# A change to a kernel

A Trainium2 kernel in raw Bass for eight cores. Each change is traced through the code before it is run; then its result is given, and at the end why.

## The inputs

From the reference program:

~~~python
kernel_name = 'mk_adj_preln_d4_adj_r2_ec4d1a'
~~~

The reference program's inputs, by name, type and shape, before any split over the cores:

~~~text
x: float32 [8, 1024, 128]
adj: int32 [8, 1024, 1024]
nodemask: float32 [8, 1024]
L0_gnn_weight: float32 [3, 128, 128]
L0_gnn_w_ih: float32 [384, 128]
L0_gnn_w_hh: float32 [384, 128]
L0_gnn_b_ih: float32 [384]
L0_gnn_b_hh: float32 [384]
L1_gnn_Wq: float32 [128, 128]
L1_gnn_Wk: float32 [128, 128]
L1_gnn_Wv: float32 [128, 128]
L1_gnn_Wo: float32 [128, 128]
L1_gnn_bo: float32 [128]
L2_gnn_W: float32 [128, 128]
L2_gnn_a: float32 [256, 1]
L3_gnn_W: float32 [128, 128]
L3_gnn_a: float32 [256, 1]
~~~

## The kernel

This version passes the check below. Parts that the changes do not touch are left out, as marked.

~~~python
from contextlib import ExitStack
from itertools import zip_longest
import concourse.bass as bass
from concourse import mybir
F32, BF16, F16, I32 = mybir.dt.float32, mybir.dt.bfloat16, mybir.dt.float16, mybir.dt.int32
ACT = mybir.ActivationFunctionType
ALU = mybir.AluOpType
P = 128
G, N, D = 8, 1024, 128
T = N // P
HALF = N // 2
TH = T // 2
LAYERS = 3
HEADS, HD = 8, 16
PAIRS = HEADS // 2
SLOT = 32
PARTS = 3
Q_BLOCKS = (0, 0, 1)
K_BLOCKS = (1, 0, 0)
ROWS = HD * len(Q_BLOCKS)
TOPS = 2
GROUP = P // 2
REST = HD * 2 * (PAIRS - 1)
# ... lines 24 to 26 left out
LAG = T // 2
UNIT_STEPS = T * PAIRS + LAG
AHEAD = 3
SLOPE = 0.2
EPS = 1e-5
NO_EDGE = -float(2 ** 100)
# ... lines 33 to 45 left out
PROBS = 16
OW = 132
GRU_COLS = {"ident": P, "wih_t": 3 * D, "w0_t": LAYERS * D, "whh_t": 3 * D, "bih": 3, "bhh": 3}
LATE_COLS = {"gat_wt": 2 * D, "gat_a": 4, "gat_arep": 4 * P, "wq": P + REST, "wk": P + REST, "wv": D, "wo": D,
             "wo_last": 2 * D, "bo": D, "slot_sum": P, "row_parts": 3}
def columns_of(tile, widths):
    at = 0
# ... lines 53 to 55 left out
def build(nc, x, adj, adj_t, nodemask, gru_pack, late_pack, gat_w, out):
    with ExitStack() as ctx:
        def sb(name, shape, dt=F32):
            return ctx.enter_context(nc.sbuf_tensor(name, shape, dt))
# ... lines 60 to 63 left out
        ident_s, wih_s, w0t_s, whh_s, bih_s, bhh_s = columns_of(gru_s, GRU_COLS)
        w0t_s = w0t_s.rearrange("p (l d) -> p l d", l=LAYERS)
        gwt_s, ga_s, garep_s, wq_s, wk_s, wv_s, wo_s, wo_last_s, bo_s, slotsum_s, rowparts_s = columns_of(late_s, LATE_COLS)
# ... lines 67 to 74 left out
        identb_s = sb("identb_s", [P, P], BF16)
        minus_s = sb("minus_s", [PARTS, P], BF16)
        alone_col = sb("alone_col", [P, T], BF16)
        alone_row = sb("alone_row", [1, N], BF16)
        top_parts = sb("top_parts", [P, T, PARTS], BF16)
        top_row = sb("top_row", [PARTS, N], BF16)
        mask_s = sb("mask_s", [P, T])
# ... lines 82 to 87 stand in the diff
        top_units = sb("top_units", [TOPS, N], F16)
        rowsq = sb("rowsq", [P, 2])
        bound = sb("bound", [P, 2])
        grow = sb("grow", [P, 2])
        product = sb("product", [P, 1])
        shrink = sb("shrink", [P, 1])
        hsum = sb("hsum", [P, 2])
        vsum = sb("vsum", [1, HEADS, HD])
        vrest = sb("vrest", [1, HEADS, HD])
        vparts = sb("vparts", [1, PARTS, HEADS, SLOT], BF16)
        vsum_rows = sb("vsum_rows", [PARTS, HEADS, SLOT], BF16)
# ... lines 99 to 104 stand in the diff
        hT = sb("hT", [P, N])
        stats = sb("stats", [P, T, 6])
        mv = sb("mv", [P, T, 2])
        rstd = sb("rstd", [P, T])
        var = sb("var", [P, T])
        minus_half = sb("minus_half", [P, T])
        h_parts = sb("h_parts", [P, 2, N], F16)
        work = sb("work", [P, PROBS, HALF])
        q_rows = sb("q_rows", [P, PAIRS, N], F16)
        k_rows = sb("k_rows", [P, PAIRS, N], F16)
        qp = sb("qp", [P, 2, N], F16)
        kp = sb("kp", [P, 2, N], F16)
        vp = sb("vp", [P, T, HEADS, SLOT])
        rowmax = sb("rowmax", [P, PAIRS, 2 * T])
# ... lines 119 to 123 left out
        first_hi = stage[:, 5, :].bitcast(F16).rearrange("p (i n) -> p i n", i=4)
# ... lines 125 to 131 left out
        psum = ctx.enter_context(nc.psum_tensor("banks", [P, 8, HALF], F32))
        halves = (slice(0, HALF), slice(HALF, N))
        quarters = (slice(0, HALF // 2), slice(HALF // 2, HALF))
        def two_banks(k):
            return psum[:, k:k + 2, :].rearrange("p a b -> p (a b)")
        workn = work[:, :, :].rearrange("p (a b) n -> p a (b n)", b=2)
# ... lines 138 to 144 left out
        f1row = qp[:, :, :].rearrange("p a n -> p (a n)").bitcast(F32)
        qmask_s, kmask_s, kunit_s = (rowparts_s[:, i:i + 1] for i in range(3))
        w_rows = {0: wq_s, 1: wk_s}
        gy, gp = work[:, 0:YBUFS, :], work[:, YBUFS:YBUFS + GBUFS, :]
        gup, gexp = work[:, 12:14, :], work[:, 14:16, :]
# ... lines 150 to 153 left out
        last_sums, spread = 7, (4, 5, 6, 7)
        def score_bank(u):
            return (4, 7)[u % 2] if u < T else (4, 7, 5, 6)[u % 4]
        def sums(k, half):
            b = (bank_b, bank_a)[half][k][0]
            return psum[:, b:b + 2, 0:2 * OW].rearrange("p b (t c) -> p b t c", c=OW)
# ... lines 160 to 166 stand in the diff
                 "hs_ready hnat_ready hi_ready lo_ready agg_ready aggT_ready hn_ready r_ready "
# ... lines 168 to 174 stand in the diff
                 "gpv_step gout_ready elu_out result_ready mask_in divided ctx_in rcp_ready spread_ready last_divided wo_ready gfold_ready").split()
        S = {n: sem(n) for n in names}
        stage_in = [sem(f"stage_in{k}") for k in range(STAGES)]
        stage_used = [sem(f"stage_used{k}") for k in range(STAGES)]
        max_in = [sem(f"max_in{u}") for u in range(UNITS)]
        def row_uses(unit):
            hp, half = divmod(unit, 2)
            return [("row", unit, hp, half * TH + i, a) for i in range(TH) for a in range(2)]
        lead_uses = row_uses(0) + [("max", 0)] + row_uses(1)[:AHEAD]
        step_uses = row_uses(1)[AHEAD:]
        for unit in range(2, UNITS):
            rows = row_uses(unit)
            step_uses += rows[:1] + [("max", unit - 1)] + rows[1:]
        step_uses += [("max", UNITS - 1)] + [("sum", hp) for hp in range(PAIRS - 1)]
        slot_order = lead_uses + step_uses + [("sum", PAIRS - 1), ("wo",)]
        slot_at = {u: n for n, u in enumerate(slot_order)}
        def slot_bank(n):
            return 2 * (n % 2)
        def streams(step):
            at = [(half, *divmod(step - half * LAG, T)) for half in range(2)]
            return [(half, hp, kt) for half, hp, kt in at if step >= half * LAG and hp < PAIRS]
        jobs = [(step, half, hp, kt, a) for step in range(UNIT_STEPS) for a in (0, 1) for half, hp, kt in streams(step)]
# ... lines 197 to 203 stand in the diff
        ROW_LOADS = 2 * (len(Q_BLOCKS) + len(K_BLOCKS))
        def rows_of(eng, keys, part):
            blocks, src, dst = ((Q_BLOCKS, qp, q_rows), (K_BLOCKS, kp, k_rows))[keys]
            eng.wait_ge(S[("part1_ready", "part2_ready")[part]], 2 * (keys + 1))
            for n, p in enumerate(blocks):
                if p == part:
                    for a in range(2):
                        eng.dma_start(dst[a * GROUP + n * HD:a * GROUP + (n + 1) * HD, 1:PAIRS, :],
                                      src[a * REST // 2:(a + 1) * REST // 2, part, :]).then_inc(S["rows_in"], 16)
        @block.sync
        def _(sp):
            sp.dma_start(xs[:, :, :], x).then_inc(x_in, 16)
            for dst, src in gru_loads:
                sp.dma_start(dst, src).then_inc(gru_in, 16)
            for n in range(2 * T):
                k, t = n % STAGES, n % T
                if n == T:
                    for dst, src in late_loads:
                        sp.dma_start(dst, src).then_inc(late_in, 16)
                if n >= STAGES:
# ... lines 224 to 229 stand in the diff
                    sp.dma_start(k_rows[a * GROUP + ROWS:a * GROUP + ROWS + TOPS, hp, :], top_units[:, :]).then_inc(S["units_in"], 16)
            def contexts(hp):
                sp.wait_ge(S["divided"], hp + 1)
                for j in range(4):
                    row = (2 * hp + j % 2) * HD
                    sp.dma_start(ctx_all[row:row + HD, halves[j // 2]], ctxn[SLOT * j:SLOT * j + HD, hp, :]).then_inc(S["ctx_in"], 16)
            def maxima_in(unit):
                hp, half = divmod(unit, 2)
                sp.wait_ge(S["maxrow_ready"], unit + 1)
                for a in range(2):
                    row = a * GROUP + ROWS
                    sp.dma_start(q_rows[row:row + TOPS, hp, halves[half]],
                                 maxrow[a * TOPS * TH:(a + 1) * TOPS * TH, unit % 2, :]).then_inc(max_in[unit], 16)
            for p in range(2):
                for keys in range(2):
                    rows_of(sp, keys, p)
            maxima_in(0)
            sp.wait_ge(S["vsum_cut"], PARTS + 1)
            sp.dma_start(vsum_rows[:, :, :], vparts[:, :, :, :]).then_inc(S["vsum_in"], 16)
# ... lines 249 to 252 left out
            for h in range(2):
                sp.wait_ge(S["result_ready"], h + 1)
                sp.dma_start(out[:, h * TH:(h + 1) * TH, :],
                             result[:, halves[h]].rearrange("p (t d) -> p t d", t=TH)).then_inc(stored, 16)
            sp.wait_ge(stored, 2 * 16)
        @block.gpsimd
        def _(pool):
# ... lines 260 to 266 left out
            pool.memset(qp[:, 0, 0:HALF], 1.0).then_inc(filled_s, 1)
            pool.memset(minus_half[:], -0.5).then_inc(filled_s, 1)
            pool.memset(vp[:, :, :, :], 0.0).then_inc(filled_s, 1)
            pool.wait_ge(filled_s, 3)
            pool.memset(vp[:, :, :, HD:HD + 1], 1.0).then_inc(filled_s, 1)
            pool.memset(wh[:, :, D:OW], 1.0).then_inc(filled_s, 1)
# ... lines 273 to 276 left out
            pool.memset(ones_b[:], 1.0).then_inc(filled_s, 1)
            pool.memset(all_but_one[:], 1.0 - N).then_inc(filled_s, 1)
# ... lines 279 to 282 left out
            pool.memset(vparts[:, 0, :, HD:HD + 1], float(N)).then_inc(filled_s, 1)
            pool.memset(hsum[:], 0.0).then_inc(filled_s, 1)
            pool.wait_ge(filled_s, FILLS)
            for n in range(T, 2 * T):
                k, t = n % STAGES, n % T
                pool.wait_ge(stage_in[k], 16 * (n // STAGES + 1))
                pool.tensor_scalar(noedge_t[:, t, :], stage[:, k, :], 0.0, NO_EDGE, ALU.is_le, ALU.mult
                                   ).then_inc(noedge_t_ready, 1)
# ... lines 291 to 295 left out
            pool.tensor_scalar(product[:], grow[:, 0:1], grow[:, 1:2], HD ** 0.5, ALU.mult, ALU.mult).then_inc(S["product_ready"], 1)
            deviations(0, 1)
            pool.wait_ge(S["vsum_saved"], 1)
            first, second, third = (vparts[:, p, :, 0:HD] for p in range(PARTS))
            pool.tensor_copy(first, vsum[:]).then_inc(S["vsum_cut"], 1)
            pool.wait_ge(S["vsum_cut"], 1)
            pool.tensor_tensor(vrest[:], vsum[:], first, ALU.subtract).then_inc(S["vsum_cut"], 1)
            pool.wait_ge(S["vsum_cut"], 2)
            pool.tensor_copy(second, vrest[:]).then_inc(S["vsum_cut"], 1)
            pool.wait_ge(S["vsum_cut"], 3)
            pool.tensor_tensor(third, vrest[:], second, ALU.subtract).then_inc(S["vsum_cut"], 1)
# ... lines 307 to 313 left out
        def _(dve):
# ... lines 315 to 330 left out
            def normalise_steps(h, summed=False):
# ... lines 332 to 350 left out
                for t in ts:
                    v.tensor_scalar(xn[:, t, :], xs[:, t, :], mv[:, t, 0:1], rstd[:, t:t + 1],
                                    ALU.subtract, ALU.mult).then_inc(S["norm_ready"], 1)
# ... lines 354 to 360 left out
            for h in range(2):
                dve.wait_ge(S["norm_ready"], TH * (h + 1))
                v.tensor_scalar(hs[:, halves[h]], flat(xn, h), 0.0, H_SCALE, ALU.max, ALU.mult).then_inc(S["hs_ready"], 1)
            dve.wait_ge(gru_in, 16 * len(gru_loads))
            v.tensor_tensor(brz_s[:], bih_s[:], bhh_s[:], ALU.add).then_inc(consts_ready, 1)
            dve.wait_ge(consts_ready, 1)
            v.tensor_scalar(nbz_s[:], brz_s[:, 1:2], -1.0, None, ALU.mult).then_inc(consts_ready, 1)
            for t in range(T):
                dve.wait_ge(stage_in[t], 16)
                v.tensor_scalar(edge01[:, t, :], stage[:, t, :], 0.0, None, ALU.not_equal).then_inc(edge_ready, 1)
                if t == 0:
                    for h in range(2):
                        dve.wait_ge(S["hi_ready"], h + 1)
                        v.tensor_tensor(h_lo[:, halves[h]], hs[:, halves[h]], h_hi[:, halves[h]], ALU.subtract
                                        ).then_inc(S["lo_ready"], 1)
            def no_edges(*ts):
                for t in ts:
                    v.tensor_scalar(noedge[:, t, :], stage[:, t, :], 0.0, NO_EDGE, ALU.is_le, ALU.mult
                                    ).then_inc(stage_used[t], 1)
            no_edges(*range(0, 4))
            v.tensor_copy(identb_s[:], ident_s[:]).then_inc(consts_ready, 1)
            v.tensor_copy(identh_s[:], ident_s[:]).then_inc(consts_ready, 1)
            v.tensor_scalar(minus_ident[:], ident_s[:], -1.0, None, ALU.mult).then_inc(consts_ready, 1)
            for l in range(LAYERS):
                for h in range(2):
                    c = halves[h]
                    if l:
# ... lines 388 to 400 stand in the diff
                    dve.wait_ge(S["hn_ready"], 2 * l + h + 1)
                    link(v.scalar_tensor_tensor(out=tT[:, c], in0=psum[:, h, :], scalar=bhh_s[:, 2:3], in1=rT[:, c],
                                                op0=ALU.add, op1=ALU.mult))
                    dve.wait_ge(S["n_ready"], 2 * l + h + 1)
                    v.tensor_tensor(tT[:, c], psum[:, 2 + h, :], tT[:, c], ALU.add).then_inc(S["t_ready"], 1)
                    dve.wait_ge(S["zT_ready"], 2 * l + h + 1)
                    link(v.tensor_tensor(zhT[:, c], zT[:, c], hT[:, c], ALU.mult))
                    dve.wait_ge(S["nT_ready"], 2 * l + h + 1)
                    dve.wait_ge(S["wT_ready"], 2 * l + h + 1)
                    link(v.tensor_tensor(tT[:, c], nT[:, c], wT[:, c], ALU.mult))
                    v.tensor_tensor(hT[:, c], tT[:, c], zhT[:, c], ALU.add).then_inc(S["h_ready"], 1)
            for h in range(2):
                dve.wait_ge(S["back_ready"], h + 1)
                link(v.tensor_tensor(flat(xs, h), psum[:, h, :], flat(xs, h), ALU.add))
            normalise(0, 1)
            for i, (keys, h, bank) in enumerate(FIRST_ROWS):
                dve.wait_ge(S["first_hi_ready"], i + 1)
                v.scalar_tensor_tensor(out=(q_rows, k_rows)[keys][:, 0, halves[h]], in0=first_hi[:, i, :], scalar=(qmask_s, kmask_s)[keys],
                                       in1=psum[:, bank, :], op0=ALU.mult, op1=ALU.add).then_inc(S["rows0_ready"], 1)
            for t in range(T):
                dve.wait_ge(stage_used[t], 1)
            def empty(use):
                n, kind = slot_at[use], use[0]
                bank = slot_bank(n)
                dve.wait_ge(S["slot_ready"], n + 1)
# ... lines 426 to 440 left out
                elif kind == "sum":
# ... lines 442 to 445 left out
                    v.tensor_tensor(ctxn[:, hp, :], pvs[:, hp, :], rl[:], ALU.mult).then_inc(S["slot_free"], 1)
                    dve.wait_ge(S["slot_free"], n + 1)
                    dve.sem_inc(S["divided"], 1)
            def last_contexts():
                n = slot_at[("sum", PAIRS - 1)]
                hp = PAIRS - 1
                dve.wait_ge(S["slot_ready"], n + 1)
# ... lines 453 to 455 left out
                def divide(i):
                    c = slice(i * P, (i + 1) * P)
                    dve.wait_ge(S["spread_ready"], i + 1)
                    v.tensor_tensor(ctxn[:, hp, c], pvs[:, hp, c], psum[:, spread[i], 0:P], ALU.mult).then_inc(S["last_divided"], 1)
# ... lines 460 to 471 left out
            def cut_maxima(unit):
                hp, half = divmod(unit, 2)
                tops = rowmax[:, hp, :].rearrange("p (a t) -> p a t", a=2)[:, :, half * TH:(half + 1) * TH]
                rest = maxrest[:, unit % 2, :].rearrange("p (a t) -> p a t", a=2)
# ... lines 476 to 479 left out
                v.scalar_tensor_tensor(out=parts[:, :, 1, :], in0=parts[:, :, 0, :], scalar=-TOP_UNIT, in1=rest,
                                       op0=ALU.mult, op1=ALU.add).then_inc(S["maxpart_ready"], 1)
            dve.wait_ge(noedge_t_ready, T)
# ... lines 483 to 497 left out
            for k in range(2):
# ... lines 499 to 501 left out
                def maxima(half):
                    c = slice(half * TH, (half + 1) * TH)
                    part = [top_parts[:, c, p] for p in range(PARTS)]
                    dve.wait_ge(S["rowmax_done"], k * T + (half + 1) * TH)
                    dve.wait_ge(S["fcol_saved"], WH_BANKS * (k + 1))
                    v.tensor_scalar(gm[:, c], mf2[:, c], SLOPE, None, ALU.mult).then_inc(S["small"], 1)
# ... lines 508 to 514 left out
                    v.tensor_tensor(part[2], gx[:, c], part[1], ALU.subtract).then_inc(S["top_ready"], 1)
# ... lines 516 to 564 left out
                for u in range(STEPS):
# ... lines 566 to 572 left out
                    elif u == T + 4:
                        for _ in range(3 if k == 0 else 2):
                            next(first_half, None)
                    elif u in (T + 5, T + 6):
                        next(first_half, None)
                for _ in first_half:
                    pass
                next_norm = normalise_steps(0) if k == 0 else iter(())
                for _ in range(NORM_FIRST):
                    next(next_norm, None)
                for _ in zip_longest(next_norm, epilogue_steps(1)):
                    pass
                if k == 0:
                    normalise(1)
        @block.scalar
        def _(act):
            a = nc.scalar
# ... lines 590 to 597 stand in the diff
            turn_in(0)
            act.wait_ge(wfold_psum, 1)
            for l in range(LAYERS):
                a.copy(wfold_s[:, l, :], psum[:, 4 + l, 0:3 * D]).then_inc(wfold_ready, 1)
            act.wait_ge(consts_ready, 2)
            for l in range(LAYERS):
                if l:
                    for h in range(2):
                        act.wait_ge(S["hnat_ready"], 2 * (l - 1) + h + 1)
                        a.activation(h_hi[:, halves[h]], psum[:, h, :], ACT.Copy, scale=H_SCALE).then_inc(S["hi_ready"], 1)
                for h in range(2):
                    c = halves[h]
                    act.wait_ge(S["agg_ready"], 2 * l + h + 1)
                    a.activation(aggT[:, c], psum[:, 2 + h, :], ACT.Copy, scale=1.0 / H_SCALE).then_inc(S["aggT_ready"], 1)
                    act.wait_ge(S["r_ready"], 2 * l + h + 1)
                    a.activation(rT[:, c], psum[:, 4 + h, :], ACT.Sigmoid, bias=brz_s[:, 0:1]).then_inc(S["rT_ready"], 1)
                    act.wait_ge(S["z_ready"], 2 * l + h + 1)
                    a.activation(zT[:, c], psum[:, 6 + h, :], ACT.Sigmoid, bias=brz_s[:, 1:2]).then_inc(S["zT_ready"], 1)
                    a.activation(wT[:, c], psum[:, 6 + h, :], ACT.Sigmoid, bias=nbz_s[:], scale=-1.0).then_inc(S["wT_ready"], 1)
                    act.wait_ge(S["t_ready"], 2 * l + h + 1)
                    a.activation(nT[:, c], tT[:, c], ACT.Tanh, bias=bih_s[:, 2:3]).then_inc(S["nT_ready"], 1)
            act.wait_ge(S["sumsq_psum"], 1)
            a.activation(bound[:], psum[:, 4, 0:2], ACT.Copy, scale=float(P * 2 ** -20)).then_inc(S["sumsq_saved"], 1)
            act.wait_ge(folded, 1)
            for k in range(2):
                a.activation(warep_s[:, k, 0, :], psum[:, 6 + k, 0:P], ACT.Copy, scale=1.0 - SLOPE).then_inc(S["gfold_ready"], 1)
                a.copy(warep_s[:, k, 1, :], psum[:, 6 + k, P:2 * P]).then_inc(S["gfold_ready"], 1)
                a.activation(gw_s[:, k, D:D + 2], psum[:, 6 + k, 2 * P:2 * P + 2], ACT.Copy, scale=1.0 - SLOPE
                             ).then_inc(S["gfold_ready"], 1)
                a.activation(gw_s[:, k, D + 2:D + 3], psum[:, 6 + k, 2 * P + 1:2 * P + 2], ACT.Copy, scale=SLOPE
                             ).then_inc(S["gfold_ready"], 1)
            act.wait_ge(S["grow_ready"], 1)
            for keys in range(2):
                a.activation(w_rows[keys], w_rows[keys], ACT.Copy, scale=grow[:, keys:keys + 1]).then_inc(S["weights_grown"], 1)
# ... lines 632 to 644 stand in the diff
                if keys:
# ... lines 646 to 659 stand in the diff
                act.wait_ge(S["pv_done"], hp * T + half * LAG + T)
                a.copy(pvs[rows, hp, :], psum[rows, 7, :]).then_inc(S["pair_saved"], 1)
            act.wait_ge(S["shrink_ready"], 1)
            for n, (step, half, hp, kt, _) in enumerate(jobs):
                act.wait_ge(S["score_ready"], n + 1)
                if n >= PROBS:
                    act.wait_ge(S["pv_done"], jobs[n - PROBS][0] + 1)
                a.activation(work[:, n % PROBS, :], psum[:, 4 + n % 3, :], ACT.Exp, scale=shrink[:]).then_inc(S["prob_ready"], 1)
                if step >= 2 and n == first_job[step] + 1:
                    for unit in unit_ends(step - 2):
# ... lines 670 to 672 left out
            a.copy(alone_row[:], psum[0:1, 7, :].bitcast(BF16)).then_inc(S["alone_saved"], 1)
            for k in range(2):
# ... lines 675 to 679 left out
                def columns(b):
                    act.wait_ge(S["wh_psum"], WH_BANKS * k + b + 1)
                    tiles, o = projected(b)
                    a.copy(fcol[:, tiles, :], o[:, :, D:WEXT]).then_inc(S["fcol_saved"], 1)
                def states(b):
                    tiles, o = projected(b)
                    a.copy(wh[:, tiles, 0:D], o[:, :, 0:D]).then_inc(S["wh_ready"], 1)
                for h in range(2):
                    act.wait_ge(S["f1_psum"], 2 * k + h + 1)
                    a.copy(f1row[:, halves[h]], psum[:, f1_bank[h], :]).then_inc(S["f1_ready"], 1)
# ... lines 690 to 729 left out
        def _(pe):
            mm = nc.tensor.matmul
# ... lines 732 to 749 left out
            def natural(l, h):
                pe.wait_ge(S["h_ready"], 2 * (l - 1) + h + 1)
                for t in range(TH):
                    last = nc.tensor.transpose(psum[:, h, t * P:(t + 1) * P],
                                               hT[:, (h * TH + t) * P:(h * TH + t + 1) * P], ident_s[:])
                return last
# ... lines 756 to 768 left out
            def input_gates(l, h):
                c = halves[h]
                pe.wait_ge(S["lo_ready"], 2 * l + h + 1)
                mm(psum[:, h, :], whh_s[:, 2 * D:3 * D], hT[:, c], start=True, stop=True).then_inc(S["hn_ready"], 1)
                pe.wait_ge(S["aggT_ready"], 2 * l + h + 1)
                mm(psum[:, 4 + h, :], wfold_s[:, l, 0:D], aggT[:, c], start=False, stop=True).then_inc(S["r_ready"], 1)
                mm(psum[:, 2 + h, :], wfold_s[:, l, 2 * D:3 * D], aggT[:, c], start=True, stop=True).then_inc(S["n_ready"], 1)
                mm(psum[:, 6 + h, :], wfold_s[:, l, D:2 * D], aggT[:, c], start=False, stop=True).then_inc(S["z_ready"], 1)
            for l in range(LAYERS):
                if l == 0:
                    pe.wait_ge(wfold_ready, LAYERS)
                    for h in range(2):
                        pe.wait_ge(S["hT_ready"], h + 1)
# ... lines 782 to 784 left out
                    rest = (T - 1,)
                else:
                    natural(l, 0).then_inc(S["hnat_ready"], 1)
                    state_gates(0)
                    aggregate(l, tiles_of(0), (0, 1))
                    natural(l, 1).then_inc(S["hnat_ready"], 1)
                    state_gates(1)
                    rest = tiles_of(1)
                for h in range(2):
                    aggregate(l, rest, (h,)).then_inc(S["agg_ready"], 1)
                    input_gates(l, h)
            pe.wait_ge(S["rT_ready"], 2 * (LAYERS - 1) + 1)
# ... lines 797 to 816 stand in the diff
                if before:
                    pe.wait_ge(S["slot_free"], before[-1] + 1)
            def row_half(use, h):
                _, unit, hp, t, a = use
                rows = slice(a * GROUP, a * GROUP + ROWS)
                return mm(psum[:, slot_bank(slot_at[use]) + h, :], q_rows[rows, hp, t * P:(t + 1) * P],
                          k_rows[rows, hp, halves[h]], start=True, stop=True)
            def fill(use):
                n, kind = slot_at[use], use[0]
                bank = slot_bank(n)
                slots_free(n)
                if kind == "row":
                    for h in range(2):
                        last = row_half(use, h)
                elif kind == "max":
                    pe.wait_ge(S["maxpart_ready"], use[1] + 1)
                    last = nc.tensor.transpose(psum[0:2 * TOPS * TH, bank, :].bitcast(F16)[:, 0:P],
                                               maxpart[:, use[1] % 2, :], identh_s[:])
                elif kind == "sum":
                    pe.wait_ge(S["pair_saved"], 2 * use[1] + 2)
                    last = mm(psum[:, bank, :], slotsum_s[:], pvs[:, use[1], :], start=True, stop=True)
                last.then_inc(S["slot_ready"], 1)
            def project():
                rows = (PAIRS - 1) * 2 * HD
                for use in slot_order[-2:]:
                    slots_free(slot_at[use])
                pe.wait_ge(S["ctx_in"], 16 * 4 * (PAIRS - 1))
                for t in range(T):
                    mm(psum[:, t % TH, t // TH * P:(t // TH + 1) * P], ctx_all[0:rows, t * P:(t + 1) * P], wo_s[0:rows, :],
                       start=(t < TH), stop=False, skip_group_check=True)
            def project_last():
                hp = PAIRS - 1
                pe.wait_ge(S["pair_saved"], UNITS)
                for i in range(TH):
                    last = mm(psum[:, last_sums, 4 * i:4 * (i + 1)], pvs[:, hp, i * P:(i + 1) * P], slotsum_s[:, 0:P:SLOT],
                              start=True, stop=True)
                last.then_inc(S["slot_ready"], 1)
                pe.wait_ge(S["rcp_ready"], 1)
                for i in range(TH):
                    mm(psum[:, spread[i], 0:P], rl[:, i * P:(i + 1) * P], ident_s[:],
                       start=True, stop=True).then_inc(S["spread_ready"], 1)
                for i in range(TH):
                    pe.wait_ge(S["last_divided"], i + 1)
                    for h in range(2):
# ... lines 861 to 883 stand in the diff
                ns = range(first_job[step], first_job[step + 1])
                for n in ns:
                    _, half, hp, kt, a = jobs[n]
                    if kt == 0:
# ... lines 888 to 938 stand in the diff
                for turn in range(2):
                    rows = []
                    while todo and not rows:
                        if todo[0][0] == "sum" and step < T * todo[0][1] + LAG + T + 2:
                            break
                        use = todo.pop(0)
                        if use[0] == "row":
                            rows.append(use)
                        else:
                            fill(use)
                            if use[0] == "sum":
# ... lines 950 to 975 stand in the diff
                last = nc.tensor.transpose(psum[0:1, 7, :].bitcast(BF16)[:, t * P:(t + 1) * P], alone_col[:, t:t + 1], identb_s[:])
            last.then_inc(S["alone_psum"], 1)
            keep_warm(WARM_NORM, 4)
            for k in range(2):
                a_banks = bank_a[k]
                def less_rows(bank, rows):
                    return mm(psum[:, bank, :], minus_s[0:rows.shape[0], :], rows, start=False, stop=True, skip_group_check=True)
                def columns_of(f, bank, h):
                    return mm(psum[:, bank, :], warep_s[:, k, f, :], hT[:, halves[h]], start=True, stop=(f == 1), skip_group_check=True)
                def f2_of(h):
                    pe.wait_ge(S["hT_ready"], 2 * (2 + k) + h + 1)
                    columns_of(1, f2_bank[h], h).then_inc(S["f2_ready"], 1)
                def f1_of(h):
                    pe.wait_ge(S["alone_saved"], 1)
                    columns_of(0, f1_bank[h], h)
                    less_rows(f1_bank[h], alone_row[:, halves[h]]).then_inc(S["f1_psum"], 1)
# ... lines 992 to 1013 left out
                def gat_scores(u):
# ... lines 1015 to 1027 left out
                    less_rows(b, top_row[:, halves[half]]).then_inc(S["gscore_ready"], 1)
# ... lines 1029 to 1057 left out
def kernel(x, adj, nodemask, L0_gnn_weight, L0_gnn_w_ih, L0_gnn_w_hh, L0_gnn_b_ih, L0_gnn_b_hh,
# ... lines 1059 to 1062 left out
    def by_row(w):
# ... lines 1064 to 1066 left out
        rest = pairs[:, 1:].transpose(0, 2, 3, 1)
# ... lines 1068 to 1082 left out
    row = np.arange(P)
# ... lines 1084 to 1107 left out
        for core in range(G):
# ... lines 1109 to 1115 left out
~~~

## The check

Each version is built for the chip and then run in the instruction-level simulator with its race detector on. The run must end, and the outputs must be finite and agree with the reference within bounds. A version can fail by a data race, a semaphore race, a deadlock, NaN or inf, wrong values, a read of memory that it has not written, or a refusal by the build. The simulator fills memory that was never written with NaN and refuses most reads of bytes that still belong to an earlier tile.

## Change 1, to the kernel above

~~~diff
--- before.py
+++ after.py
@@ -82,6 +82,7 @@
         ones_s = sb("ones_s", [P, P])
         identh_s = sb("identh_s", [P, P], F16)
         minus_ident = sb("minus_ident", [P, P], F16)
+        minus_lows = sb("minus_lows", [P, P], F16)
         ones_b = sb("ones_b", [P, PARTS], BF16)
         all_but_one = sb("all_but_one", [PARTS, 1])
         lone = sb("lone", [PARTS, N], BF16)
@@ -99,6 +100,7 @@
         edge01 = sb("edge01", [P, T, N], F16)
         noedge = sb("noedge", [P, T, N], BF16)
         noedge_t = sb("noedge_t", [P, T, N], BF16)
+        crossed = sb("crossed", [P, T, HALF], BF16)
         stage = sb("stage", [P, STAGES, N], I32)
         xs = sb("xs", [P, T, D])
         xn = sb("xn", [P, T, D])
@@ -160,7 +162,7 @@
         gru_in, late_in = sem("gru_in"), sem("late_in")
         consts_ready, filled_s, folded, wfold_psum, wfold_ready = (
             sem(n) for n in ("consts_ready", "filled", "folded", "wfold_psum", "wfold_ready"))
-        CONSTS, FILLS = 5, 14
+        CONSTS, FILLS = 6, 14
         edge_ready, noedge_t_ready = sem("edge_ready"), sem("noedge_t_ready")
         x_in, stored = sem("x_in"), sem("stored")
         names = ("chain var_ready rstd_ready norm_ready turned hT_ready "
@@ -168,7 +170,7 @@
                  "n_ready z_ready rT_ready zT_ready wT_ready t_ready nT_ready h_ready back_ready "
                  "rowsq_ready sumsq_psum sumsq_saved bounded grow_ready product_ready shrink_ready weights_grown units_in "
                  "first_ready first_hi_ready rows0_ready proj_ready part1_ready rest_ready part2_ready rows_in maxpart_ready maxrow_ready rowmax_done "
-                 "lone_psum lone_ready vsum_psum vsum_saved vsum_cut vsum_in "
+                 "later_low later_rows hsum_ready crossed_in lone_psum lone_ready vsum_psum vsum_saved vsum_cut vsum_in "
                  "slot_ready slot_free v_psum v_ready score_ready prob_ready pv_done pair_saved "
                  "wh_psum wh_ready f2_ready f1_psum f1_ready fcol_saved alone_ready alone_psum alone_saved "
                  "small less_one top_ready top_psum toprow_ready gscore_ready relu_ready arg_ready gprob_ready "
@@ -197,7 +199,9 @@
         first_job = [sum(1 for j in jobs if j[0] < step) for step in range(UNIT_STEPS + 1)]
         def unit_ends(step):
             return [2 * hp + half for half, hp, kt in streams(step) if kt == T - 1]
-        FIRST_ROWS = ((0, 0, 0), (1, 0, 2), (1, 1, 1), (0, 1, 3))
+        FIRST_ROWS = ((0, 0, 0), (1, 0, 2), (1, 1, 1))
+        LATER_ROWS = 4
+        rest_bank = ((5, 6), (7, 4))
         block = ctx.enter_context(nc.Block())
         gru_loads = [(gru_s[:], gru_pack)]
         late_loads = [(late_s[:], late_pack), (gw_s[:, :, 0:D], gat_w)]
@@ -224,6 +228,10 @@
                     sp.wait_ge(stage_used[k], 1)
                 sp.dma_start(stage[:, k, :], (adj, adj_t)[n // T][t * P:(t + 1) * P, :]).then_inc(stage_in[k], 16)
             sp.dma_start(mask_s[:, :], nodemask).then_inc(S["mask_in"], 16)
+            sp.wait_ge(noedge_t_ready, T)
+            for r in range(2):
+                sp.dma_start(crossed[(1 - r) * GROUP:(2 - r) * GROUP, :, :], noedge_t[r * GROUP:(r + 1) * GROUP, :, HALF:N]
+                             ).then_inc(S["crossed_in"], 16)
             sp.wait_ge(filled_s, FILLS)
             for a in range(2):
                 for hp in range(1, PAIRS):
@@ -388,13 +396,13 @@
                         dve.wait_ge(S["hi_ready"], 2 * l + h + 1)
                         v.scalar_tensor_tensor(out=h_lo[:, c], in0=psum[:, h, :], scalar=H_SCALE, in1=h_hi[:, c],
                                                op0=ALU.mult, op1=ALU.subtract).then_inc(S["lo_ready"], 1)
-                if l:
-                    no_edges(*range(2 + 2 * l, 4 + 2 * l))
                 if l == 1:
+                    no_edges(*range(4, T))
                     dve.wait_ge(late_in, 16 * len(late_loads))
                     for keys in range(2):
                         v.tensor_tensor_reduce(squares[:, keys, :], w_rows[keys], w_rows[keys], 1.0, 0.0, ALU.mult, ALU.add,
                                                rowsq[:, keys:keys + 1]).then_inc(S["rowsq_ready"], 1)
+                    v.tensor_scalar(minus_lows[:], ident_s[:], qmask_s, None, ALU.mult).then_inc(consts_ready, 1)
                 for h in range(2):
                     c = halves[h]
                     dve.wait_ge(S["rT_ready"], 2 * l + h + 1)
@@ -590,8 +598,7 @@
             def turn_in(k, banks=(0, 1), hs=(0, 1)):
                 for h in hs:
                     act.wait_ge(S["turned"], 2 * k + h + 1)
-                    a.activation(hT[:, h * HALF:(h + 1) * HALF], psum[:, banks[h], :], ACT.Relu,
-                                 accum_out=hsum[:, h:h + 1] if k == 1 else None).then_inc(S["hT_ready"], 1)
+                    a.activation(hT[:, h * HALF:(h + 1) * HALF], psum[:, banks[h], :], ACT.Relu).then_inc(S["hT_ready"], 1)
             for h in range(2):
                 act.wait_ge(S["hs_ready"], h + 1)
                 a.copy(h_hi[:, halves[h]], hs[:, halves[h]]).then_inc(S["hi_ready"], 1)
@@ -632,13 +639,13 @@
             act.wait_ge(filled_s, FILLS)
             for h in range(2):
                 act.wait_ge(S["lone_psum"], h + 1)
-                a.activation(lone[:, halves[h]], psum[0:PARTS, 4 + h, :], ACT.Relu, scale=1.0 / NO_EDGE, bias=all_but_one[:]
+                a.activation(lone[:, halves[h]], psum[0:PARTS, 5 - h, :], ACT.Relu, scale=1.0 / NO_EDGE, bias=all_but_one[:]
                              ).then_inc(S["lone_ready"], 1)
             turn_in(1)
             def part(keys, h, p):
                 out = (qp, kp)[keys][0:REST, p, halves[h]]
                 act.wait_ge(S[("proj_ready", "rest_ready")[p]], 2 * keys + h + 1)
-                a.copy(out, psum[0:REST, 4 + 2 * keys + h, :]).then_inc(S[("part1_ready", "part2_ready")[p]], 1)
+                a.copy(out, psum[0:REST, rest_bank[keys][h], :]).then_inc(S[("part1_ready", "part2_ready")[p]], 1)
             act.wait_ge(noedge_t_ready, T)
             for i, (keys, h, bank) in enumerate(FIRST_ROWS):
                 act.wait_ge(S["first_ready"], i + 1)
@@ -646,14 +653,23 @@
                     a.activation(first_hi[:, i, :], psum[:, bank, :], ACT.Identity, bias=kunit_s).then_inc(S["first_hi_ready"], 1)
                 else:
                     a.copy(first_hi[:, i, :], psum[:, bank, :]).then_inc(S["first_hi_ready"], 1)
-            for p in range(2):
-                for keys in range(2):
-                    for h in range(2):
-                        part(keys, h, p)
+            n = len(FIRST_ROWS)
+            act.wait_ge(S["first_ready"], n + 1)
+            a.copy(first_hi[:, n, :], psum[:, LATER_ROWS, :]).then_inc(S["first_hi_ready"], 1)
+            act.wait_ge(S["later_low"], 1)
+            a.copy(q_rows[:, 0, halves[1]], psum[:, LATER_ROWS, :]).then_inc(S["later_rows"], 1)
+            for keys in range(2):
+                for h in range(2):
+                    part(keys, h, 0)
+            for h in range(2):
+                a.activation(workn[:, h, 0:HALF], hT[:, halves[h]], ACT.Copy, accum_out=hsum[:, h:h + 1]).then_inc(S["hsum_ready"], 1)
+            for keys in range(2):
+                for h in range(2):
+                    part(keys, h, 1)
             act.wait_ge(S["v_psum"], 2)
-            a.copy(vp[:, :, :, 0:HD], two_banks(4).rearrange("p (t h d) -> p t h d", t=T, h=HEADS)).then_inc(S["v_ready"], 1)
+            a.copy(vp[:, :, :, 0:HD], two_banks(5).rearrange("p (t h d) -> p t h d", t=T, h=HEADS)).then_inc(S["v_ready"], 1)
             act.wait_ge(S["vsum_psum"], 1)
-            a.copy(vsum[:], psum[0:1, 6, 0:D].rearrange("p (h d) -> p h d", h=HEADS)).then_inc(S["vsum_saved"], 1)
+            a.copy(vsum[:], psum[0:1, 7, 0:D].rearrange("p (h d) -> p h d", h=HEADS)).then_inc(S["vsum_saved"], 1)
             def save(unit):
                 hp, half = divmod(unit, 2)
                 rows = slice(half * GROUP, (half + 1) * GROUP)
@@ -797,20 +813,22 @@
             pe.wait_ge(S["rowsq_ready"], 2)
             pe.wait_ge(filled_s, FILLS)
             mm(psum[:, 4, 0:2], ones_s[:], rowsq[:], start=True, stop=True).then_inc(S["sumsq_psum"], 1)
-            for h in range(2):
-                natural(LAYERS, h).then_inc(S["back_ready"], 1)
+            def lone_rows(h):
+                for t in range(T):
+                    pe.wait_ge(noedge_t_ready, t + 1)
+                    last = mm(psum[0:PARTS, 5 - h, :], ones_b[:], noedge_t[:, t, halves[h]], start=(t == 0), stop=(t == T - 1))
+                last.then_inc(S["lone_psum"], 1)
+            natural(LAYERS, 0).then_inc(S["back_ready"], 1)
+            pe.wait_ge(S["rT_ready"], 2 * LAYERS)
+            lone_rows(0)
+            natural(LAYERS, 1).then_inc(S["back_ready"], 1)
             pe.wait_ge(late_in, 16 * len(late_loads))
             for k in range(2):
                 mm(psum[:, 6 + k, 0:2 * P], gwt_s[:, k, :], garep_s[:, k, :, :].rearrange("p c n -> p (c n)"), start=True, stop=True)
                 last = mm(psum[:, 6 + k, 2 * P:2 * P + 2], gwt_s[:, k, :], ga_s[:, k, :], start=True, stop=True)
             last.then_inc(folded, 1)
             pe.wait_ge(S["sumsq_saved"], 1)
-            pe.wait_ge(S["rT_ready"], 2 * LAYERS)
-            pe.wait_ge(noedge_t_ready, T)
-            for h in range(2):
-                for t in range(T):
-                    last = mm(psum[0:PARTS, 4 + h, :], ones_b[:], noedge_t[:, t, halves[h]], start=(t == 0), stop=(t == T - 1))
-                last.then_inc(S["lone_psum"], 1)
+            lone_rows(1)
             turn_out(1)
             def slots_free(n):
                 before = [m for m in range(n) if slot_bank(m) == slot_bank(n)]
@@ -861,23 +879,27 @@
                         last = mm(psum[:, i, h * P:(h + 1) * P], ctxn[:, hp, i * P:(i + 1) * P], wo_last_s[:, h, :],
                                   start=False, stop=True, skip_group_check=True)
                     last.then_inc(S["wo_ready"], 1)
-            def values():
-                for h in range(2):
-                    for t in range(TH):
-                        last = mm(psum[:, 4 + h, t * P:(t + 1) * P], hT[:, (h * TH + t) * P:(h * TH + t + 1) * P],
-                                  wv_s[:], start=True, stop=True)
-                    last.then_inc(S["v_psum"], 1)
+            def values(h):
+                pe.wait_ge(S["part2_ready"], 2)
+                for t in range(TH):
+                    last = mm(psum[:, 5 + h, t * P:(t + 1) * P], hT[:, (h * TH + t) * P:(h * TH + t + 1) * P],
+                              wv_s[:], start=True, stop=True)
+                last.then_inc(S["v_psum"], 1)
             def mask(n):
                 _, half, hp, kt, a = jobs[n]
                 if n >= 3:
                     pe.wait_ge(S["prob_ready"], n - 2)
-                mm(psum[:, 4 + n % 3, :], identb_s[:], noedge_t[:, kt, halves[half]], start=True, stop=False)
+                for r in range(2):
+                    rows, cols = slice(r * GROUP, (r + 1) * GROUP), slice((r ^ half) * GROUP, ((r ^ half) + 1) * GROUP)
+                    edges = (noedge_t[rows, kt, halves[0]], crossed[rows, kt, :])[half]
+                    mm(psum[cols, 4 + n % 3, :], identb_s[rows, rows], edges, start=True, stop=False, skip_group_check=True)
             def score(n):
                 _, half, hp, kt, a = jobs[n]
                 rows = slice(a * GROUP, a * GROUP + ROWS + TOPS)
                 mm(psum[:, 4 + n % 3, :], k_rows[rows, hp, kt * P:(kt + 1) * P], q_rows[rows, hp, halves[half]],
-                   start=False, stop=True).then_inc(S["score_ready"], 1)
-            def context(step):
+                   start=False, stop=True, skip_group_check=True).then_inc(S["score_ready"], 1)
+            def context(step, part):
+                cols = quarters[part]
                 pe.wait_ge(S["prob_ready"], first_job[step + 1])
                 if step == 0:
                     pe.wait_ge(S["vsum_in"], 16)
@@ -888,51 +910,79 @@
                         if hp:
                             pe.wait_ge(S["pair_saved"], 2 * hp + half - 1)
                         j = 2 * half + a
-                        mm(psum[SLOT * j:SLOT * (j + 1), 7, :], vsum_rows[:, 2 * hp + a, :], lone[:, halves[half]], start=True, stop=False)
+                        mm(psum[SLOT * j:SLOT * (j + 1), 7, cols], vsum_rows[:, 2 * hp + a, :], lone[:, halves[half]][:, cols],
+                           start=(part == 0), stop=False, skip_group_check=True)
                 for n in ns:
                     _, half, hp, kt, a = jobs[n]
                     j = 2 * half + a
-                    last = mm(psum[SLOT * j:SLOT * (j + 1), 7, :], vp[:, kt, 2 * hp + a, :], work[:, n % PROBS, :],
-                              start=False, stop=(kt == T - 1))
-                last.then_inc(S["pv_done"], 1)
+                    last = mm(psum[SLOT * j:SLOT * (j + 1), 7, cols], vp[:, kt, 2 * hp + a, :], work[:, n % PROBS, cols],
+                              start=False, stop=(kt == T - 1), skip_group_check=True)
+                if part:
+                    last.then_inc(S["pv_done"], 1)
             pe.wait_ge(S["weights_grown"], 2)
             for i, (keys, h, bank) in enumerate(FIRST_ROWS):
                 pe.wait_ge(S["hT_ready"], 2 + h + 1)
                 mm(psum[:, bank, :], w_rows[keys][:, 0:P], hT[:, halves[h]], start=True, stop=True).then_inc(S["first_ready"], 1)
             pe.wait_ge(S["lone_ready"], 2)
             pe.wait_ge(S["gfold_ready"], 2 * 4)
-            for keys in range(2):
+            mm(psum[:, LATER_ROWS, :], w_rows[0][:, 0:P], hT[:, halves[1]], start=True, stop=False, skip_group_check=True
+               ).then_inc(S["first_ready"], 1)
+            pe.wait_ge(consts_ready, CONSTS)
+            def later_low():
+                n = len(FIRST_ROWS)
+                pe.wait_ge(S["first_hi_ready"], n + 1)
+                mm(psum[:, LATER_ROWS, :], minus_lows[:], first_hi[:, n, :], start=False, stop=True, skip_group_check=True
+                   ).then_inc(S["later_low"], 1)
+            def project_rest(keys, h):
+                if (keys, h) == (1, 1):
+                    pe.wait_ge(S["later_rows"], 1)
+                mm(psum[0:REST, rest_bank[keys][h], :], w_rows[keys][:, P:P + REST], hT[:, halves[h]], start=True, stop=False,
+                   skip_group_check=True).then_inc(S["proj_ready"], 1)
+            def rest_low(keys):
                 for h in range(2):
-                    mm(psum[0:REST, 4 + 2 * keys + h, :], w_rows[keys][:, P:P + REST], hT[:, halves[h]], start=True, stop=False,
-                       skip_group_check=True).then_inc(S["proj_ready"], 1)
-            pe.wait_ge(consts_ready, CONSTS)
-            pe.wait_ge(S["rows0_ready"], 3)
-            def rest(keys, h):
-                pe.wait_ge(S["part1_ready"], 2 * keys + h + 1)
-                mm(psum[0:REST, 4 + 2 * keys + h, :], minus_ident[0:REST, 0:REST], (qp, kp)[keys][0:REST, 0, halves[h]],
-                   start=False, stop=True, skip_group_check=True).then_inc(S["rest_ready"], 1)
+                    pe.wait_ge(S["part1_ready"], 2 * keys + h + 1)
+                    mm(psum[0:REST, rest_bank[keys][h], :], minus_ident[0:REST, 0:REST], (qp, kp)[keys][0:REST, 0, halves[h]],
+                       start=False, stop=True, skip_group_check=True).then_inc(S["rest_ready"], 1)
             def value_sums():
                 pe.wait_ge(S["part2_ready"], 3)
+                pe.wait_ge(S["hsum_ready"], 2)
                 for h in range(2):
-                    last = mm(psum[0:1, 6, 0:D], hsum[:, h:h + 1], wv_s[:], start=(h == 0), stop=(h == 1))
+                    last = mm(psum[0:1, 7, 0:D], hsum[:, h:h + 1], wv_s[:], start=(h == 0), stop=(h == 1))
                 last.then_inc(S["vsum_psum"], 1)
-            def all_values():
-                pe.wait_ge(S["part2_ready"], 2)
-                values()
-            between = {1: lambda: rest(0, 0), 2: lambda: rest(0, 1), 3: lambda: rest(1, 0), 4: lambda: rest(1, 1),
-                       6: all_values, 7: value_sums}
-            for i, use in enumerate(lead_uses):
-                if i == 1:
-                    pe.wait_ge(S["rows0_ready"], 4)
-                fill(use)
-                if i in between:
-                    between[i]()
+            rows = iter(lead_uses)
+            def next_row():
+                fill(next(rows))
+            pe.wait_ge(S["rows0_ready"], len(FIRST_ROWS))
+            next_row()
+            next_row()
+            later_low()
+            project_rest(0, 0)
+            next_row()
+            project_rest(0, 1)
+            next_row()
+            project_rest(1, 0)
+            next_row()
+            project_rest(1, 1)
+            next_row()
+            rest_low(0)
+            next_row()
+            next_row()
+            rest_low(1)
+            next_row()
+            next_row()
+            values(0)
+            next_row()
+            values(1)
+            next_row()
+            value_sums()
             pe.wait_ge(S["v_ready"], 1)
             pe.wait_ge(S["vsum_saved"], 1)
             keep_warm(WARM_SCORES, 7)
             todo = list(step_uses)
             for step in range(UNIT_STEPS):
                 for half, hp, kt in streams(step):
+                    if kt == 0 and half and not hp:
+                        pe.wait_ge(S["crossed_in"], 16 * 2)
                     if kt == 0:
                         pe.wait_ge(max_in[2 * hp + half], 16 * 2)
                 ns = list(range(first_job[step], first_job[step + 1]))
@@ -950,26 +1000,26 @@
                                 break
                     a = 1 - rows[0][4] if rows else turn
                     now = [n for n in ns if jobs[n][4] == a]
-                    order_now = now
-                    for n in order_now:
+                    if rows and rows[0] == row_uses(2)[0]:
+                        pe.wait_ge(S["rows_in"], 16 * ROW_LOADS)
+                        pe.wait_ge(S["units_in"], 16 * 2 * (PAIRS - 1))
+                    for n in now:
                         mask(n)
                     if rows:
-                        if rows[0] == row_uses(2)[0]:
-                            pe.wait_ge(S["rows_in"], 16 * ROW_LOADS)
-                            pe.wait_ge(S["units_in"], 16 * 2 * (PAIRS - 1))
                         slots_free(slot_at[rows[0]])
                     for h in range(2):
                         if rows:
                             last = row_half(rows[0], h)
-                        if h < len(order_now):
-                            score(order_now[h])
+                        if h < len(now):
+                            score(now[h])
                     if rows:
                         last.then_inc(S["slot_ready"], 1)
-                if step:
-                    context(step - 1)
+                    if step:
+                        context(step - 1, turn)
                 if step == UNIT_STEPS - 1:
                     project()
-            context(UNIT_STEPS - 1)
+            for part in range(2):
+                context(UNIT_STEPS - 1, part)
             project_last()
             pe.wait_ge(S["alone_ready"], 1)
             for t in range(T):
~~~

### Trace

1. The diff in order.
 - New SBUF `minus_lows` (F16, 256 B a partition) and `crossed` (BF16, 8×512×2 = 8192 B).
 - `CONSTS` 5→6, and four new semaphores.
 - `FIRST_ROWS` loses (0,1,3), replaced by `LATER_ROWS = 4`. `rest_bank` is ((5,6),(7,4)).
 - Sync: two DMAs fill `crossed`.
 - Vector: `no_edges` for tiles 4–7 moves to layer 1, and `minus_lows` is written.
 - Scalar: `turn_in` loses `accum_out`; lone banks become 5-h; later-row copies and separate `hsum` activations are added; values sit in banks 5,6 and the vsum in bank 7.
 - PE: `lone_rows` is split around `natural`; values, projections and lead rows are reordered; each mask becomes two 64-row matmuls; `context` is split by column quarter and runs once per turn.

2. Constants and layer 1. `consts_ready` increments are brz, nbz, identb, identh, minus_ident, minus_lows, six in all, which equals `CONSTS`. The last follows `dve.wait_ge(late_in, ...)`, so `qmask_s` has landed. Does moving the no_edges starve a load? Sync issues the late loads at n = T, before its first `stage_used` wait, and tiles 4–7 are released earlier than before. No cycle forms.

3. Lone rows. `lone_rows(0)` writes bank 5, last the r gate of h = 1; `rT_ready` ≥ 6 precedes it. Its noedge_t waits need only the pool, the adj_t loads and stage_used, none of which need `back_ready`, so holding up `natural(LAYERS, 1)` cannot hang. `lone_rows(1)` writes bank 4 after `sumsq_saved`. The fold into banks 6,7 follows `natural(LAYERS, 1)`, whose `h_ready` 6 implies the z readers ended. The lone activations read banks 5 then 4, matching `5 - h`.

4. Later rows. Bank 4 is written after `lone_ready` 2. Scalar waits `first_ready` 4 and copies to `first_hi[:, 3, :]`, the fourth of four slots. PE waits `first_hi_ready` 4 and adds diag(qmask)·first_hi with start=False onto set bits. That is the old formula `in0*qmask + psum`. Scalar then copies to `q_rows[:, 0, halves[1]]` after `later_low`. The eight unit-0 rows read only q half 0 and both k halves, covered by `rows0_ready` 3. Unit 1 rows come after `project_rest(1, 1)`, which waits `later_rows`. The copy also covers rows 48,49 and 112,113, which `maxima_in(1)` overwrites; that DMA depends on unit-1 maxima and so follows.

5. Bank reuse afterwards. Banks 5,6,7 for `project_rest` are free by lone_ready and gfold_ready 8; bank 4 is free by later_rows. `rest_low` follows part1. `values` in 5,6 waits part2_ready 2, exactly the two readers of 5 and 6. `value_sums` in 7 waits part2_ready 3, the reader of 7. Is bank 4, read by the fourth part2, free for mask(0)? PE waits `v_ready`, incremented by a later Scalar instruction, and the Trainium skill's PSUM page states ScalarE's queue is strict FIFO. Lead rows: 12 `next_row` calls against 8 + 1 + 3 uses.

6. hsum. Who owns `workn[:, h, 0:HALF]`, that is work slots 0 and 2? If the left-out aliases put GRU temporaries there, those ended before h_ready, hence before back, norm and turned. Exp jobs 0 and 2 write there only after score_ready, and PE passed `hsum_ready` 2 before any score. The read of `hT` by its own writer is ordered through hT_ready → first_ready. `hsum` is zeroed before FILLS.

7. Masks. For half 0, r = 0/1 writes quadrants of partitions 0–63/64–127 from noedge_t of the same rows. For half 1, cols are (r^1), and `crossed[rows r]` holds noedge_t rows of 1-r, columns 512–1023. So output partitions 0–63 get rows 0–63. Each start=True clears only its two quadrants, and score then adds over all four. Both mask tiles go to different quadrants, so the row-tile collision rule for one bank × quadrant is not met between them. The score, on 64 rows and 128 columns, then writes the bank that the other row tile's mask just wrote. The skill reports that collision for tiles "of one tiling mode"; these differ in mode, and program order completes matmuls in turn. A small doubt stays. `crossed_in` 32 is waited at step 4, the first half-1 job, with both DMAs counted in full.

8. Context by quarters. Part 0 with start=True clears a whole 2 KiB bank on quadrant j. Part 1 with start=False finds clear bits in columns 256–511 and overwrites, then accumulates. Does a part-0 clear hit live part-1 data? Step s part 1 precedes step s+1 part 0, and a new hp waits pair_saved first. `pv_done` rises only in part 1, after both reads of `work`, as the 16-slot reuse needs.

9. Deadlock from running context earlier? Context(8, 0) now sits in turn 0 of step 9 and waits pair_saved 1. The save of unit 0 runs on Scalar after job first_job[9]+1. Turn 0 must therefore score two jobs. The first step row is (t5, a=1), so turn 0 takes a = 0 jobs, with both halves active: indices first_job and first_job+1. Both are scored before the wait. One-stream steps would hang here, but kt = 0 with hp > 0 occurs at s = 8,12,16,20,24,28, run at steps 9 to 29, and both streams run from 4 to 31. The half-1 case, s = 12, needs pair_saved 2, saved in step 13 after its second job. It closes. Last trip: both parts of context(35) follow the loop, and project_last waits for all saves.

10. Moved waits. `rows_in` and `units_in` before the masks depend on parts already done and Sync DMAs issued after `filled_s` and noedge_t; neither needs those masks. Space: 8448 B is added, but the total cannot be formed because allocations are left out, so it remains unproved. The possible unseen use of CONSTS is likewise not decidable.

11. Weighing. No printed line breaks an order, a count or a value. The riskiest new access is context's part-0 wait on pair_saved in turn 0, closed by the two jobs that turn 0 scores at steps 9 to 29. Remaining doubts are SBUF room and the mixed row tiles. The forecast is a pass.

Verdict before the run: it passes the check (chance of passing: 79 in 100).

### Result

The version passed the check.

## Why change 1 passed

A near version failed with a data race:

~~~text
PsumBankConflict: PSUM bank conflict (core 0): PE WRITE(banks) and the earlier PE WRITE(banks) both use PSUM bank 4, partitions 0-31, and nothing orders them: the earlier instruction is PE instruction #272 and engine PE is only synchronized with PE instructions through #263. PSUM collision: two Tensor Engine matmuls from different row tiles (stationary operands at SBUF partitions 0 and 64, tiling mode 64x128) write the same PSUM bank quadrant (partitions 0-127 and 0-127) without ordering. The PE array runs different row tiles of one tiling mode concurrently; on trn2 this is NRT error 1004 (PSUM_COLLISION) at 4 or more fp32 columns per matmul and silently wrong sums at 1-2 columns.
[cut]
~~~

From that version to this one (the hunks that bear on the fault; 2 others are left out):

~~~diff
--- before.py
+++ after.py
@@ -101,4 +101,5 @@
         noedge = sb("noedge", [P, T, N], BF16)
         noedge_t = sb("noedge_t", [P, T, N], BF16)
+        crossed = sb("crossed", [P, T, HALF], BF16)
         stage = sb("stage", [P, STAGES, N], I32)
         xs = sb("xs", [P, T, D])
@@ -228,4 +229,8 @@
                 sp.dma_start(stage[:, k, :], (adj, adj_t)[n // T][t * P:(t + 1) * P, :]).then_inc(stage_in[k], 16)
             sp.dma_start(mask_s[:, :], nodemask).then_inc(S["mask_in"], 16)
+            sp.wait_ge(noedge_t_ready, T)
+            for r in range(2):
+                sp.dma_start(crossed[(1 - r) * GROUP:(2 - r) * GROUP, :, :], noedge_t[r * GROUP:(r + 1) * GROUP, :, HALF:N]
+                             ).then_inc(S["crossed_in"], 16)
             sp.wait_ge(filled_s, FILLS)
             for a in range(2):
@@ -881,20 +886,19 @@
                               wv_s[:], start=True, stop=True)
                 last.then_inc(S["v_psum"], 1)
-            def mask(n, rows, start):
+            def mask(n):
                 _, half, hp, kt, a = jobs[n]
-                rows = slice(rows * GROUP, (rows + 1) * GROUP)
-                mm(psum[:, 4 + n % 3, :], identb_s[rows, :], noedge_t[rows, kt, halves[half]], start=start, stop=False)
-            def own_mask(n):
                 if n >= 3:
                     pe.wait_ge(S["prob_ready"], n - 2)
-                mask(n, jobs[n][4], True)
-            def other_mask(n):
-                mask(n, 1 - jobs[n][4], False)
+                for r in range(2):
+                    rows, cols = slice(r * GROUP, (r + 1) * GROUP), slice((r ^ half) * GROUP, ((r ^ half) + 1) * GROUP)
+                    edges = (noedge_t[rows, kt, halves[0]], crossed[rows, kt, :])[half]
+                    mm(psum[cols, 4 + n % 3, :], identb_s[rows, rows], edges, start=True, stop=False, skip_group_check=True)
             def score(n):
                 _, half, hp, kt, a = jobs[n]
                 rows = slice(a * GROUP, a * GROUP + ROWS + TOPS)
                 mm(psum[:, 4 + n % 3, :], k_rows[rows, hp, kt * P:(kt + 1) * P], q_rows[rows, hp, halves[half]],
-                   start=False, stop=True).then_inc(S["score_ready"], 1)
-            def context(step):
+                   start=False, stop=True, skip_group_check=True).then_inc(S["score_ready"], 1)
+            def context(step, part):
+                cols = quarters[part]
                 pe.wait_ge(S["prob_ready"], first_job[step + 1])
                 if step == 0:
@@ -976,4 +982,6 @@
             for step in range(UNIT_STEPS):
                 for half, hp, kt in streams(step):
+                    if kt == 0 and half and not hp:
+                        pe.wait_ge(S["crossed_in"], 16 * 2)
                     if kt == 0:
                         pe.wait_ge(max_in[2 * hp + half], 16 * 2)
@@ -996,23 +1004,21 @@
                         pe.wait_ge(S["rows_in"], 16 * ROW_LOADS)
                         pe.wait_ge(S["units_in"], 16 * 2 * (PAIRS - 1))
-                    own_mask(now[0])
+                    for n in now:
+                        mask(n)
                     if rows:
                         slots_free(slot_at[rows[0]])
-                        row_half(rows[0], 0)
-                    if len(now) > 1:
-                        own_mask(now[1])
-                        other_mask(now[0])
-                        score(now[0])
-                        other_mask(now[1])
-                    else:
-                        other_mask(now[0])
-                    score(now[-1])
+                    for h in range(2):
+                        if rows:
+                            last = row_half(rows[0], h)
+                        if h < len(now):
+                            score(now[h])
                     if rows:
-                        row_half(rows[0], 1).then_inc(S["slot_ready"], 1)
-                if step:
-                    context(step - 1)
+                        last.then_inc(S["slot_ready"], 1)
+                    if step:
+                        context(step - 1, turn)
                 if step == UNIT_STEPS - 1:
                     project()
-            context(UNIT_STEPS - 1)
+            for part in range(2):
+                context(UNIT_STEPS - 1, part)
             project_last()
             pe.wait_ge(S["alone_ready"], 1)
~~~

The place most likely to break is the mask, now two 64-row matmuls into one bank. The deciding rule is in the message and in the Trainium skill's PSUM page: different row tiles of one tiling mode must not write the same bank × quadrant unordered.

The near version broke it. `own_mask` and `other_mask` took `identb_s[rows, :]` from opposite partition halves and both wrote `psum[:, 4 + n % 3, :]`, all 128 partitions; `score` then wrote there from the own half. The message reports row tiles 0 and 64, mode 64x128, bank 4. It does not name the lines; likely `other_mask` against `own_mask` or `score`, since `row_half` uses banks 0–3.

In this version `psum[cols, 4 + n % 3, :]` with `cols` from `r ^ half` sends the two row tiles to different 64-partition halves. For half 1, `crossed` supplies the edges of the other half's rows, and `crossed_in` ≥ 32 comes before its first use.

`score` still writes all 128 partitions of that bank, but with 128 columns after 64-column masks, so likely in another tiling mode; the simulator reported nothing there. The PSUM page also quotes AWS as forbidding different row tiles one bank at the same time, without the quadrant limit. The chip was not run.

The trace in hindsight. The forecast was right. Step 7 decided it: the two mask tiles write different quadrants, which the near version's run shows to be the live risk. Step 11 ranked the `pair_saved` wait above it.

Step 2 is false in "tiles 4–7 are released earlier than before": the old `range(2 + 2 * l, 4 + 2 * l)` gave 4 and 5 at layer 1 and 6 and 7 at layer 2, so 6 and 7 alone move. Step 1 has the same slip, "`no_edges` for tiles 4–7 moves to layer 1". Step 7 is false in "on 64 rows": `ROWS + TOPS` is 50.

The result settles, for the checker, the SBUF room and the mixed tiles of step 7. Steps 6 and 10 leaned on left-out aliases and allocations.

To carry over. When a matmul is split into row tiles that write one PSUM bank, check for each pair of row tiles in the same tiling mode that their output partitions lie in different quadrants or that something orders them. Where this moves rows across halves, check too that the moved operand is waited for in full.
